# A change to a kernel

A Trainium2 kernel in raw Bass. Each change is traced through the code before it is run; then its result is given, and at the end why.

## The inputs

From the reference program:

~~~python
kernel_name = 'mk_adj_ffn_d2_adj_r2_713ed9'
~~~

The reference program's inputs, by name, type and shape:

~~~text
x: float32 [2048, 128]
adj: int32 [2048, 2048]
L0_gnn_W_gcn: float32 [127, 127]
L0_gnn_W_att: float32 [128, 128]
L0_gnn_a_att: float32 [256, 1]
L0_ffn_weight: float32 [128, 128]
L0_ffn_bias: float32 [128]
L1_gnn_W: float32 [128, 128]
L1_gnn_a: float32 [256, 1]
L1_ffn_Wq_pk: float32 [128, 1024]
L1_ffn_pk_keys: float32 [2, 128, 8, 64]
L1_ffn_Wq: float32 [128, 1024]
L1_ffn_keys_table: float32 [131072, 128]
L1_ffn_values_table: float32 [131072, 128]
L1_ffn_Wo: float32 [1024, 128]
~~~

## The kernel

This version passes the check below. Parts that the changes do not touch are left out, as marked.

~~~python
from contextlib import ExitStack
import concourse.bass as bass
from concourse import mybir
F32 = mybir.dt.float32
BF16 = mybir.dt.bfloat16
I32 = mybir.dt.int32
U32 = mybir.dt.uint32
ALU = mybir.AluOpType
ACT = mybir.ActivationFunctionType
X = mybir.AxisListType.X
P = 128
N = 2048
T = N // P
D = 128
G = 4
GT = T // G
GC = N // G
HEADS = 8
NKEY = 128
TOPK = 16
DK = D // 2
NKV = NKEY * NKEY
QSCALE = float(D) ** -0.5
LN_EPS = 1e-5
MASK_FILL = -9e15
CAUSAL_FILL = -1e30
LOWEST = -3.0e38
ARC_MIN = 1.0 + 1e-7
ARC_ROOT = 4.8828128e-4
NORM2_MIN = 1e-30
MIN_NORM = 1e-15
LNS_EPS = 1e-8
ALPHA = 0.2
RING = 4
QUARTERS = 4
QK = TOPK // QUARTERS
AHEAD = 4
ROW_SLOTS = (3, 6)
OUT_BANKS = ((0, 1, 5, 6), (1, 5, 6))
TURN_BANKS = (2, 3, 4)
GROUPS = [(0, 1), (1, 4), (4, 8), (8, 12), (12, 16)]
GROUP_AT = {13: 0, 23: 1, 43: 2, 58: 3}
QUERY_AT = {15: 0, 25: 1, 37: 2, 50: 3}
SIM_AT = {17: 0, 27: 1, 39: 2, 52: 3}
ELU_AT = {7: 0, 17: 1, 34: 2, 50: 3}
NORM_AT = {10: 0, 20: 1, 37: 2, 55: 3}
BEST_AT = {32: 0, 46: 1, 60: 2}
EARLY_ELU_AT = {28: 0, 44: 1, 60: 2}
WIDE_BANKS = (1, 2, 3, 0)
STAIRS = [(0, 1, 16), (1, 1, 8), (2, 2, 5), (4, 4, 3), (8, 8, 1)]
NCAND = sum(n * w for _, n, w in STAIRS)
class Count:
    def __init__(self):
        self.n = 0
    def one(self):
        self.n += 1
        return 1
def build(nc, x_d, adj_d, wg_d, watt_d, aatt_d, wffn_d, bffn_d, wgat_d, agat_d, wpkq_d, pkk_d, table_d, wo_d, out_d):
    with ExitStack() as ctx:
        def sb(name, shape, dt=F32):
            return ctx.enter_context(nc.sbuf_tensor(name, shape, dt))
        def sem(name):
            return ctx.enter_context(nc.semaphore(name))
        ps = ctx.enter_context(nc.psum_tensor("ps", [P, 8, 512], F32))
        xs = sb("xs", [P, T, D])
        aT = sb("aT", [P, N])
        work = sb("work", [P, 5 * N])
        ring = sb("ring", [P, RING, TOPK, 2 * D])
        staged = sb("staged", [P, 3, N], I32)
        prow = sb("prow", [P, 3, N])
# ... lines 71 to 83 left out
        def prow_of(layer, t):
            s = t % ROW_SLOTS[layer]
            return prow[:, s, :] if s < 3 else stagedf[:, s - 3, :]
        kv = work[:, 0:2 * N].rearrange("p (t c) -> p t c", t=T)
        kT = work[:, 2 * N:3 * N]
        prob = work[:, 3 * N:5 * N].rearrange("p (s n) -> p s n", s=2)
        ident = sb("ident", [P, P])
# ... lines 91 to 117 left out
        qpk = sb("qpk", [P, P])
        qT = sb("qT", [P, 8, P])
        sim = sb("sim", [P, 2, 2 * NKEY])
        simr = sb("simr", [P, 2, NKEY])
        pos = sb("pos", [P, 2, TOPK], U32)
        half = sb("half", [P, 2, 2, TOPK])
        cand = sb("cand", [P, 2, NCAND])
        candr = sb("candr", [P, NCAND])
        best = sb("best", [P, 2, TOPK])
        bpos = sb("bpos", [P, TOPK], U32)
        bposf = sb("bposf", [P, TOPK])
        pick = sb("pick", [P, TOPK, NCAND])
        rowf = sb("rowf", [P, TOPK])
        rows = sb("rows", [P, RING, TOPK], U32)
        nbest = sb("nbest", [P, 2])
        wexp = sb("wexp", [P, 2, TOPK])
        wsum = sb("wsum", [P, 2])
        wrec = sb("wrec", [P, 2])
        wgt = sb("wgt", [P, 4, TOPK])
        hoff = sb("hoff", [P, 1])
        acc = sb("acc", [P, 2, 2 * D])
        fin = sb("fin", [P, 4, D])
        acc_ps = ps[:, 0, 0:2 * D]
        iota_ps = ps[:, 0, 2 * D:2 * D + NCAND]
        cand_ps = ps[:, 0, 3 * D:3 * D + NCAND]
        nmax = sb("nmax", [P, 2])
        psum_row = sb("psum_row", [P, 4])
        prec = sb("prec", [P, 4])
        oT = sb("oT", [P, P])
        in_w, in_wg, in_fold, in_adj = sem("in_w"), sem("in_wg"), sem("in_fold"), [sem(f"in_adj{i}") for i in range(3)]
        in_x = [sem(f"in_x{i}") for i in range(G)]
        fold_full, fold_sb, norm_ok = sem("fold_full"), sem("fold_sb"), sem("norm_ok")
        u_full, u_copied, squares_ok, elu_ok = sem("u_full"), sem("u_copied"), sem("squares_ok"), sem("elu_ok")
        s_raw, s2c_ok, factor_ok, bias_ok = sem("s_raw"), sem("s2c_ok"), sem("factor_ok"), sem("bias_ok")
        abs_full, sig_ok = sem("abs_full"), sem("sig_ok")
        const_pool = sem("const_pool")
        wg_zero, const_ok, sign_ok = sem("wg_zero"), sem("const_ok"), sem("sign_ok")
        staged_free, dve_done = sem("staged_free"), sem("dve_done")
        to_act, from_act = sem("to_act"), sem("from_act")
        rows_ready, tr_full, tr_sb = sem("rows_ready"), sem("tr_full"), sem("tr_sb")
        prep_sb = sem("prep_sb")
        abs_ready, sgn_full, sgn_sb = sem("abs_ready"), sem("sgn_full"), sem("sgn_sb")
        t_ready, v_ready, lr_ready = sem("t_ready"), sem("v_ready"), sem("lr_ready")
        p_ready, p_used, pt_full, pt_sb = sem("p_ready"), sem("p_used"), sem("pt_full"), sem("pt_sb")
        hp_full, hp_free = sem("hp_full"), sem("hp_free")
        h_full, h_sb, s2_full, s2_sb = sem("h_full"), sem("h_sb"), sem("s2_full"), sem("s2_sb")
        bank7_free, act_ln = sem("bank7_free"), sem("act_ln")
        head_in, head_used, wo_in, wo_used = sem("head_in"), sem("head_used"), sem("wo_in"), sem("wo_used")
        qp_full, qp_sb, sim_full, sim_sb, sim_free = sem("qp_full"), sem("qp_sb"), sem("sim_full"), sem("sim_sb"), sem("sim_free")
        best_ready, wexp_ready, rows_full = sem("best_ready"), sem("wexp_ready"), sem("rows_full")
        gathered = [[sem(f"gathered{i}_{q}") for q in range(QUARTERS)] for i in range(RING)]
        slot_free = sem("slot_free")
        kv_full, kt_full, kt_sb = sem("kv_full"), sem("kt_full"), sem("kt_sb")
        s_full, nmax_full, prob_full = sem("s_full"), sem("nmax_full"), sem("prob_full")
        ot_full, ot_sb, proj_full, bank1_free = sem("ot_full"), sem("ot_sb"), sem("proj_full"), sem("bank1_free")
        out_ready, out_done = sem("out_ready"), sem("out_done")
        block = ctx.enter_context(nc.Block())
        @block.sync
        def _(sp):
            x_t = x_d.rearrange("(t p) d -> p t d", p=P)
            for g in range(G):
                sp.dma_start(xs[:, g * GT:(g + 1) * GT, :], x_t[:, g * GT:(g + 1) * GT, :]).then_inc(in_x[g], 16)
            sp.wait_ge(in_fold, 16 * 4)
            sp.wait_ge(in_w, 16 * 3)
            for t in range(T):
                if t >= 3:
                    sp.wait_ge(staged_free, t - 2)
                sp.dma_start(staged[:, t % 3, :], adj_d[t * P:(t + 1) * P, :]).then_inc(in_adj[t % 3], 16)
            def load_head(h):
                sp.dma_start(wpkq[:, :], wpkq_d[h]).then_inc(head_in, 16)
                sp.dma_start(keyd[0:DK, 0:NKEY], pkk_d[h, 0:DK, :]).then_inc(head_in, 16)
                sp.dma_start(keyd[DK:2 * DK, NKEY:2 * NKEY], pkk_d[h, DK:2 * DK, :]).then_inc(head_in, 16)
# ... lines 190 to 206 left out
        def _(pool):
# ... lines 208 to 216 left out
                                    base=0, pattern=[[-1, P]], channel_multiplier=1).then_inc(const_pool, 1)
            nc.gpsimd.iota(iota[:, :], pattern=[[1, NCAND]], base=0, channel_multiplier=0,
                           allow_small_or_imprecise_dtypes=True).then_inc(const_pool, 1)
            pool.wait_ge(const_pool, 7)
            pool.sem_inc(const_ok, 1)
            for g in range(G):
                pool.wait_ge(norm_ok, G + g + 1)
                part = xs[:, g * GT:(g + 1) * GT, :]
                nc.gpsimd.tensor_tensor(part, part, bffn[:, :].unsqueeze(1).to_broadcast([P, GT, D]), ALU.add).then_inc(bias_ok, 1)
            def gather(t):
                pool.wait_ge(rows_full, 1)
                pool.sem_inc(rows_full, -1)
                pool.wait_ge(slot_free, 1)
                pool.sem_inc(slot_free, -1)
                for k in range(TOPK):
                    nc.gpsimd.indirect_dma_start(
                        ring[:, t % RING, k, :], None, table_d,
                        bass.IndirectOffsetOnAxis(ap=rows[:, t % RING, k:k + 1], axis=0),
                    ).then_inc(gathered[t % RING][k // QK], 16)
            with pool.Fori(0, HEADS):
                for t in range(T):
                    gather(t)
        @block.vector
        def _(dve):
            v = nc.vector
            c = Count()
            S = [sc[:, i, :] for i in range(24)]
            def bc(a, w):
                return a.unsqueeze(2).to_broadcast([P, T, w])
            def ask():
                dve.wait_ge(from_act, 1)
                dve.sem_inc(from_act, -1)
            def moments(lo, hi):
                for t in range(lo, hi):
                    v.bn_stats(stats[:, t, :], xs[:, t, :]).then_inc(dve_done, c.one())
            def variance(lo, hi):
                dve.wait_ge(dve_done, c.n)
                for t in range(lo, hi):
                    v.bn_aggr(mv[:, t, :], stats[:, t, :]).then_inc(dve_done, c.one())
                dve.wait_ge(dve_done, c.n)
                v.tensor_scalar(S[0][:, lo:hi], mv[:, lo:hi, 1], LN_EPS, None, ALU.add).then_inc(to_act, 1)
            def inverse(lo, hi):
                var, tmp, r = S[0][:, lo:hi], S[1][:, lo:hi], S[2][:, lo:hi]
                ask()
                v.tensor_tensor(tmp, var, r, ALU.mult).then_inc(dve_done, c.one())
                dve.wait_ge(dve_done, c.n)
                v.tensor_tensor(tmp, tmp, r, ALU.mult).then_inc(dve_done, c.one())
                dve.wait_ge(dve_done, c.n)
                v.tensor_scalar(tmp, tmp, -0.5, 1.5, ALU.mult, ALU.add).then_inc(dve_done, c.one())
                dve.wait_ge(dve_done, c.n)
                v.tensor_tensor(r, r, tmp, ALU.mult).then_inc(dve_done, c.one())
                dve.wait_ge(dve_done, c.n)
            def normalize(lo, hi):
                for t in range(lo, hi):
                    ins = v.tensor_scalar(xn[:, t, :], xs[:, t, :], mv[:, t, 0:1], S[2][:, t:t + 1],
                                         ALU.subtract, ALU.mult)
                    if t % GT == GT - 1:
                        ins.then_inc(norm_ok, 1)
                    else:
                        ins.then_inc(dve_done, c.one())
            for h in range(2):
# ... lines 278 to 286 left out
            dve.wait_ge(norm_ok, G)
            v.tensor_scalar(S[5], xn[:, :, 0], ARC_MIN, None, ALU.max).then_inc(dve_done, c.one())
            dve.wait_ge(dve_done, c.n)
            v.tensor_scalar(S[6], S[5], 1.0, None, ALU.subtract).then_inc(dve_done, c.one())
            dve.wait_ge(dve_done, c.n)
            v.scalar_tensor_tensor(S[4], S[5], 1.0, S[6], ALU.add, ALU.mult).then_inc(dve_done, c.one())
            dve.wait_ge(in_w, 16 * 3)
            v.scalar_tensor_tensor(wabs[:, :], wffn[:, :], -1.0, wffn[:, :], ALU.mult, ALU.max).then_inc(dve_done, c.one())
            dve.wait_ge(dve_done, c.n)
            v.tensor_scalar(wabs[:, :], wabs[:, :], LNS_EPS, None, ALU.add).then_inc(prep_sb, 1)
            dve.wait_ge(squares_ok, G)
            v.tensor_scalar(S[3], S[3], NORM2_MIN, None, ALU.max).then_inc(to_act, 1)
            def tangent_squares(g):
                dve.wait_ge(u_full, g + 1)
                v.tensor_copy(s2b[:, g * GC:(g + 1) * GC], ps[:, g, :]).then_inc(u_copied, 1)
                dve.wait_ge(u_copied, g + 1)
                for i in range(GT):
                    t = g * GT + i
                    v.tensor_tensor_reduce(hB[:, t, 1:D], s2t[:, t, 1:D], s2t[:, t, 1:D], 1.0, 0.0,
                                           ALU.mult, ALU.add, S[10][:, t:t + 1]).then_inc(dve_done, c.one())
# ... lines 307 to 319 left out
            dve.wait_ge(dve_done, c.n)
            v.tensor_scalar(S[15], S[15], NORM2_MIN, None, ALU.max).then_inc(to_act, 1)
            dve.wait_ge(s_raw, 1)
            v.tensor_copy(sraw[:, :, :], ps[:, 0, 0:2 * T].rearrange("p (t k) -> p t k", t=T)).then_inc(dve_done, c.one())
# ... lines 324 to 331 left out
            v.tensor_tensor(S[12], S[11], S[11], ALU.mult).then_inc(to_act, 1)
            v.tensor_scalar(S[22], S[11], MIN_NORM, None, ALU.max).then_inc(dve_done, c.one())
            v.tensor_tensor(S[23], S[13], S[10], ALU.mult).then_inc(dve_done, c.one())
            dve.wait_ge(dve_done, c.n)
# ... lines 336 to 338 left out
            ask()
            v.tensor_scalar(S[6], S[1], ARC_MIN, None, ALU.max).then_inc(dve_done, c.one())
            dve.wait_ge(dve_done, c.n)
            v.scalar_tensor_tensor(S[7], S[11], ARC_ROOT, S[6], ALU.max, ALU.add).then_inc(to_act, 1)
# ... lines 343 to 345 left out
            def columns():
                for g in range(G):
                    dve.wait_ge(s2_full, 1)
                    dve.sem_inc(s2_full, -1)
                    v.tensor_copy(s2b[:, g * GC:(g + 1) * GC], ps[:, WIDE_BANKS[g], :]).then_inc(dve_done, c.one())
                dve.wait_ge(dve_done, c.n)
                dve.sem_inc(s2_sb, 1)
# ... lines 353 to 355 left out
            def masked(layer, t):
# ... lines 357 to 375 left out
                else:
# ... lines 377 to 380 left out
                    dve.wait_ge(dve_done, c.n)
                    v.tensor_scalar(nb[:, col], mm[:, col], -1.0, None, ALU.mult).then_inc(dve_done, c.one())
                    if t % RING == RING - 1:
                        dve.sem_inc(slot_free, 1)
            def leaky(t):
                dve.wait_ge(v_ready, 1)
                dve.sem_inc(v_ready, -1)
                row = prow_of(1, t)
                v.scalar_tensor_tensor(row, row, ALPHA, row, ALU.mult, ALU.max).then_inc(lr_ready, 1)
            def collect(layer, t):
                dve.wait_ge(hp_full, 1)
                dve.sem_inc(hp_full, -1)
                v.reciprocal(rinv[:, t:t + 1], rsum[:, t:t + 1]).then_inc(dve_done, c.one())
                dve.wait_ge(dve_done, c.n)
                v.tensor_scalar(u[:, t, :], ps[:, OUT_BANKS[layer][t % len(OUT_BANKS[layer])], 0:D], rinv[:, t:t + 1], None, ALU.mult).then_inc(dve_done, c.one())
                dve.wait_ge(dve_done, c.n)
                dve.sem_inc(hp_free, 1)
            def rows_done(layer):
                dve.wait_ge(p_used, ROW_SLOTS[layer])
                dve.sem_inc(p_used, -ROW_SLOTS[layer])
            def early_elu_in(g):
                cols = slice(g * GC, (g + 1) * GC)
                v.tensor_scalar(hT[:, cols], uf[:, cols], 0.0, None, ALU.min).then_inc(to_act, 1)
            def early_elu_out(g):
                cols = slice(g * GC, (g + 1) * GC)
                ask()
                v.scalar_tensor_tensor(uf[:, cols], hT[:, cols], -1.0, uf[:, cols], ALU.add, ALU.max).then_inc(elu_ok, 1)
# ... lines 408 to 424 left out
            def elu_in(g):
                lo, hi = GROUPS[g]
                v.tensor_scalar(fin[:, 0:hi - lo, :], u[:, lo:hi, :], 0.0, None, ALU.min).then_inc(to_act, 1)
            def elu_out(g):
                lo, hi = GROUPS[g]
# ... lines 430 to 440 left out
                dve.wait_ge(dve_done, c.n)
                v.tensor_scalar(S[0][:, lo:hi], mv[:, lo:hi, 1], LN_EPS, None, ALU.add).then_inc(to_act, 1)
            def normal(g):
                lo, hi = GROUPS[g]
# ... lines 445 to 462 left out
            dve.wait_ge(squares_ok, 2 * G + 2)
            v.tensor_scalar(S[4], S[3], 1.0, None, ALU.add).then_inc(dve_done, c.one())
            dve.wait_ge(dve_done, c.n)
            v.tensor_scalar(S[3], S[3], NORM2_MIN, None, ALU.max).then_inc(to_act, 1)
            ask()
            v.tensor_scalar(S[6], S[8], ARC_MIN, None, ALU.max).then_inc(dve_done, c.one())
            dve.wait_ge(dve_done, c.n)
            v.scalar_tensor_tensor(S[13], S[7], ARC_ROOT, S[6], ALU.max, ALU.add).then_inc(to_act, 1)
# ... lines 471 to 489 left out
            dve.wait_ge(squares_ok, 2 * G + 4)
            v.tensor_scalar(S[3], S[3], NORM2_MIN, None, ALU.max).then_inc(to_act, 1)
            ask()
            v.reciprocal(S[20], S[17]).then_inc(dve_done, c.one())
# ... lines 494 to 514 left out
            for g in range(G):
                cols = slice(g * GC, (g + 1) * GC)
                dve.wait_ge(abs_full, g + 1)
                v.tensor_scalar(hT[:, cols], hT[:, cols], LNS_EPS, None, ALU.add).then_inc(abs_ready, 1)
            for g in range(G):
                cols = slice(g * GC, (g + 1) * GC)
# ... lines 521 to 538 left out
            def settle():
                dve.wait_ge(dve_done, c.n)
            def find_start(t):
                s = t % 2
                dve.wait_ge(sim_sb, 1)
                dve.sem_inc(sim_sb, -1)
                dve.sem_inc(sim_free, 1)
                v.max(half[:, 0, 0, 0:8], sim[:, s, 0:NKEY])
                v.max(half[:, 1, 0, 0:8], sim[:, s, NKEY:2 * NKEY]).then_inc(dve_done, c.one())
            def find_replace(t):
                s = t % 2
                for p in range(2):
                    one = sim[:, s, p * NKEY:(p + 1) * NKEY]
                    v.match_replace(simr[:, p, :], half[:, p, 0, 0:8], one, LOWEST)
                    v.max_index(pos[:, p, 0:8], half[:, p, 0, 0:8], one)
            def find_second(t):
                for p in range(2):
                    v.max(half[:, p, 0, 8:16], simr[:, p, :])
            def find_index(t):
                for p in range(2):
                    v.max_index(pos[:, p, 8:16], half[:, p, 0, 8:16], simr[:, p, :])
            def find_rows(t):
                v.tensor_copy(half[:, 0, 1, :], pos[:, 0, :])
                v.tensor_scalar(half[:, 1, 1, :], pos[:, 1, :], float(NKEY), hoff[:, 0:1], ALU.mult, ALU.add)
            def find_pairs(t):
                at = 0
                for i0, n, w in STAIRS:
                    out = cand[:, :, at:at + n * w].rearrange("p c (i j) -> p c i j", i=n)
                    first = half[:, 0, :, i0:i0 + n].unsqueeze(3).to_broadcast([P, 2, n, w])
                    second = half[:, 1, :, 0:w].unsqueeze(2).to_broadcast([P, 2, n, w])
                    v.tensor_tensor(out, first, second, ALU.add)
                    at += n * w
            def find_best(t):
                v.tensor_copy(cand_ps, cand[:, 1, :])
                v.max(best[:, t % 2, 0:8], cand[:, 0, :])
            def find_best_replace(t):
                v.match_replace(candr[:, :], best[:, t % 2, 0:8], cand[:, 0, :], LOWEST)
                v.max_index(bpos[:, 0:8], best[:, t % 2, 0:8], cand[:, 0, :])
                v.tensor_scalar(nbest[:, t % 2:t % 2 + 1], best[:, t % 2, 0:1], -1.0, None, ALU.mult)
            def find_best_second(t):
                v.max(best[:, t % 2, 8:16], candr[:, :]).then_inc(best_ready, 1)
            def find_best_index(t):
                v.tensor_copy(bposf[:, 0:8], bpos[:, 0:8])
                v.max_index(bpos[:, 8:16], best[:, t % 2, 8:16], candr[:, :]).then_inc(dve_done, c.one())
            def look_up_1(t):
                v.tensor_copy(bposf[:, 8:16], bpos[:, 8:16]).then_inc(dve_done, c.one())
            def look_up_2(t):
                v.tensor_tensor(pick[:, :, :], bposf[:, :].unsqueeze(2).to_broadcast([P, TOPK, NCAND]),
                                iota_ps.unsqueeze(1).to_broadcast([P, TOPK, NCAND]), ALU.is_equal).then_inc(dve_done, c.one())
            def look_up_3(t):
                v.tensor_tensor(pick[:, :, :], pick[:, :, :],
                                cand_ps.unsqueeze(1).to_broadcast([P, TOPK, NCAND]), ALU.mult).then_inc(dve_done, c.one())
            def look_up_4(t):
                v.tensor_reduce(rowf[:, :], pick[:, :, :], X, ALU.add).then_inc(dve_done, c.one())
            def look_up_5(t):
                v.tensor_copy(rows[:, t % RING, :], rowf[:, :]).then_inc(rows_full, 1)
            def weigh_1(t):
                dve.wait_ge(wexp_ready, 1)
                dve.sem_inc(wexp_ready, -1)
                v.reciprocal(wrec[:, t % 2:t % 2 + 1], wsum[:, t % 2:t % 2 + 1])
            def weigh_2(t):
                v.tensor_scalar(wgt[:, t % 4, :], wexp[:, t % 2, :], wrec[:, t % 2:t % 2 + 1], None, ALU.mult)
            def sum_rows(t, k):
                row, w = ring[:, t % RING, k, :], wgt[:, t % 4, k:k + 1]
                if k == 0:
                    return v.tensor_scalar(acc_ps, row, w, None, ALU.mult)
                out = acc_ps if k < TOPK - 1 else kv[:, t, :] if t > 0 else acc[:, 0, :]
                return v.scalar_tensor_tensor(out, row, w, acc_ps, ALU.mult, ALU.add)
            def score_max(t):
                dve.wait_ge(s_full, 1)
                dve.sem_inc(s_full, -1)
                v.reduce_max(nmax[:, t % 2:t % 2 + 1],
                             ps[:, 4:8, :].rearrange("p b n -> p (b n)")[:, 0:(t + 1) * P], X,
                             negate=True).then_inc(nmax_full, 1)
            def add_out_1(t):
                dve.wait_ge(proj_full, 1)
                dve.sem_inc(proj_full, -1)
                v.reciprocal(prec[:, t % 4:t % 4 + 1], psum_row[:, t % 4:t % 4 + 1])
            def add_out_2(t):
                if t == T - 1:
                    dve.sem_inc(wo_used, 1)
                v.scalar_tensor_tensor(xs[:, t, :], ps[:, 1, P:2 * P], prec[:, t % 4:t % 4 + 1], xs[:, t, :],
                                       ALU.mult, ALU.add).then_inc(bank1_free, 1)
            def landed(h, t, q):
                dve.wait_ge(gathered[t % RING][q], h * (16 * QK * (T // RING)) + 16 * QK * (t // RING + 1))
            def sum_even(t, k):
                sum_rows(t, k).then_inc(dve_done, c.one())
            def sum_odd(t, k):
                settle()
                sum_rows(t, k).then_inc(dve_done, c.one())
                settle()
            def find_halves(t):
                find_start(t)
                if t == 0:
                    v.tensor_copy(iota_ps, iota[:, :])
                settle()
                for f in (find_replace, find_second, find_index):
                    f(t)
                    v.drain()
            def find_all(t):
                for f in (find_rows, find_pairs, find_best, find_best_replace, find_best_second):
                    f(t)
                    v.drain()
                for f in (find_best_index, look_up_1, look_up_2, look_up_3, look_up_4):
                    f(t)
                    settle()
                look_up_5(t)
            def step(h, t, first, last):
                a = (t + AHEAD) % T
                find = not (last and t >= T - AHEAD)
                prev = not (first and t == 0)
                out = not (first and t < 2)
                weigh = not (last and t >= T - AHEAD + 1)
                if t == T - AHEAD and find:
                    v.tensor_scalar(hoff[:, :], hoff[:, :], float(NKV), None, ALU.add)
                if find:
                    find_start(a)
                settle()
                if last and t == T - 1:
                    score_max(t - 1)
                landed(h, t, 0)
                sum_even(t, 0)
# ... lines 661 to 670 left out
                if find:
                    find_second(a)
                if prev and (t - 1) % T < 8:
                    score_max((t - 1) % T)
                sum_odd(t, 3)
                landed(h, t, 1)
                sum_even(t, 4)
                if find:
                    find_index(a)
                if prev and (t - 1) % T >= 8 and not (last and t == T - 1):
                    score_max((t - 1) % T)
                sum_odd(t, 5)
                sum_even(t, 6)
# ... lines 684 to 689 left out
                sum_even(t, 8)
                if find:
                    find_pairs(a)
                if weigh:
                    weigh_2((t + AHEAD - 1) % T)
                sum_odd(t, 9)
                sum_even(t, 10)
                if find:
                    find_best(a)
                sum_odd(t, 11)
                landed(h, t, 3)
                sum_even(t, 12)
                if find:
                    find_best_replace(a)
                sum_odd(t, 13)
                sum_even(t, 14)
                if find:
                    find_best_second(a)
                settle()
                if t == 0:
                    sum_rows(t, TOPK - 1).then_inc(dve_done, c.one())
                    settle()
                else:
                    sum_rows(t, TOPK - 1).then_inc(kv_full, 1)
                    v.drain()
                dve.sem_inc(slot_free, 1)
                if find:
                    find_best_index(a)
                    settle()
                    look_up_1(a)
                    settle()
                    look_up_2(a)
                    settle()
                    look_up_3(a)
                    settle()
                    look_up_4(a)
                    settle()
                    look_up_5(a)
                if last and t == T - 1:
                    settle()
                    dve.sem_inc(out_ready, 1)
            def weigh(t):
                weigh_1(t)
                v.drain()
                weigh_2(t)
            dve.sem_inc(sim_free, 1)
# ... lines 736 to 790 left out
            elu_out(4)
            normal(4)
            settle()
            dve.sem_inc(dve_done, -c.n)
            c.n = 0
            for t in range(T):
                step(0, t, True, False)
            settle()
            dve.sem_inc(dve_done, -c.n)
            c.n = 0
            with dve.Fori(1, HEADS - 1) as h:
                for t in range(T):
                    step(h, t, False, False)
                settle()
                dve.sem_inc(dve_done, -c.n)
                c.n = 0
            for t in range(T):
                step(HEADS - 1, t, False, True)
            score_max(T - 1)
            add_out_1(T - 2)
            v.drain()
            add_out_2(T - 2)
            add_out_1(T - 1)
            v.drain()
            v.scalar_tensor_tensor(xs[:, T - 1, :], ps[:, 1, P:2 * P], prec[:, 3:4], xs[:, T - 1, :],
                                   ALU.mult, ALU.add).then_inc(out_ready, 1)
        @block.scalar
        def _(act):
            s = nc.scalar
            S = [sc[:, i, :] for i in range(24)]
            act.wait_ge(wg_zero, 1)
            act.dma_start(wcat[1:D, 1:D], wg_d).then_inc(in_wg, 16)
            act.dma_start(watt[:, :], watt_d).then_inc(in_fold, 16)
            act.dma_start(wgat[:, :], wgat_d).then_inc(in_fold, 16)
            act.dma_start(avec[:, 0, :], aatt_d).then_inc(in_fold, 16)
            act.dma_start(avec[:, 1, :], agat_d).then_inc(in_fold, 16)
            act.dma_start(wffn[:, :], wffn_d).then_inc(in_w, 16)
            act.dma_start(bffn[0:64, :], bffn_d.partition_broadcast(64)).then_inc(in_w, 16)
            act.dma_start(bffn[64:P, :], bffn_d.partition_broadcast(64)).then_inc(in_w, 16)
            def answer(out, in_, func, scale=1.0):
                act.wait_ge(to_act, 1)
                act.sem_inc(to_act, -1)
                s.activation(out, in_, func, scale=scale).then_inc(from_act, 1)
            def turned(reader):
                for g in range(G):
                    act.wait_ge(tr_full, 1)
                    act.sem_inc(tr_full, -1)
                    s.activation(aT[:, g * GC:(g + 1) * GC], ps[:, g, :], ACT.Copy).then_inc(reader, 1)
            def after_ln(out, ln, scale):
                act.wait_ge(act_ln, 1)
                act.sem_inc(act_ln, -1)
                return s.activation(out, ln, ACT.Exp, scale=scale)
            def root(out, ln, in_, bias=0.0):
                act.wait_ge(to_act, 1)
                act.sem_inc(to_act, -1)
                s.activation(ln, in_, ACT.Ln, bias=bias).then_inc(act_ln, 1)
                after_ln(out, ln, 0.5).then_inc(from_act, 1)
            def norm_root(lo, hi):
                act.wait_ge(to_act, 1)
                act.sem_inc(to_act, -1)
                s.activation(S[1][:, lo:hi], S[0][:, lo:hi], ACT.Ln).then_inc(act_ln, 1)
                after_ln(S[2][:, lo:hi], S[1][:, lo:hi], -0.5).then_inc(from_act, 1)
            def norm_roots():
                for h in range(2):
                    norm_root(h * T // 2, (h + 1) * T // 2)
            def sinh_parts(x):
                act.wait_ge(to_act, 1)
                act.sem_inc(to_act, -1)
                s.activation(S[16], x, ACT.Ln).then_inc(act_ln, 1)
                after_ln(S[17], S[16], 0.5).then_inc(act_ln, 1)
                act.wait_ge(act_ln, 1)
                act.sem_inc(act_ln, -1)
                s.activation(S[18], S[17], ACT.Exp)
                s.activation(S[19], S[17], ACT.Exp, scale=-1.0).then_inc(from_act, 1)
            def turned(g):
                act.wait_ge(tr_full, 1)
                act.sem_inc(tr_full, -1)
                s.activation(aT[:, g * GC:(g + 1) * GC], ps[:, g, :], ACT.Copy).then_inc(tr_sb, 1)
            def squares(g, of, out, to):
                for i in range(GT):
                    t = g * GT + i
                    ins = s.activation(to[:, t, 1:D], of(t), ACT.Square, accum_out=out[:, t:t + 1])
                ins.then_inc(squares_ok, 1)
# ... lines 874 to 908 left out
            def attend(layer):
                def turned_probs(n):
                    act.wait_ge(pt_full, 1)
                    act.sem_inc(pt_full, -1)
                    s.activation(ptg[:, n % 3, :], ps[:, TURN_BANKS[n % 3], :], ACT.Copy).then_inc(pt_sb, 1)
                def add_s1(t):
                    act.wait_ge(t_ready, 1)
                    act.sem_inc(t_ready, -1)
                    row = prow_of(1, t)
                    s.activation(row, row, ACT.Identity, bias=s1[:, t:t + 1]).then_inc(v_ready, 1)
                def probs(t):
                    row = prow_of(layer, t)
                    if layer == 0:
                        act.wait_ge(t_ready, 1)
                        act.sem_inc(t_ready, -1)
                    else:
                        act.wait_ge(lr_ready, 1)
                        act.sem_inc(lr_ready, -1)
                    s.activation(row, row, ACT.Exp, bias=nb[:, t:t + 1],
                                 accum_out=rsum[:, t:t + 1]).then_inc(p_ready, 1)
# ... lines 929 to 952 left out
                for t in range(T):
# ... lines 954 to 960 left out
                    beside(4 * t + 2)
                    if layer == 1 and t + 4 < T:
                        add_s1(t + 4)
                    turned_probs(4 * t + 3)
                    beside(4 * t + 3)
            def elu_exp(g):
                lo, hi = GROUPS[g]
                answer(fin[:, 0:hi - lo, :], fin[:, 0:hi - lo, :], ACT.Exp)
            def early_exp(g):
                cols = slice(g * GC, (g + 1) * GC)
                answer(hT[:, cols], hT[:, cols], ACT.Exp)
            def group_out(g):
                lo, hi = GROUPS[g]
                act.wait_ge(tr_full, 1)
                act.sem_inc(tr_full, -1)
                s.activation(aT[:, lo * P:hi * P], ps[:, 7, 0:(hi - lo) * P], ACT.Copy).then_inc(bank7_free, 1)
            def query_out():
                act.wait_ge(qp_full, 1)
                act.sem_inc(qp_full, -1)
                s.activation(qpk[:, :], ps[:, 7, 0:P], ACT.Copy).then_inc(qp_sb, 1)
            def sim_out(t):
                act.wait_ge(sim_full, 1)
                act.sem_inc(sim_full, -1)
                s.activation(sim[:, t % 2, :], ps[:, 7, 2 * P:4 * P], ACT.Copy).then_inc(sim_sb, 1)
                s.activation(qT[:, t % 8, :], ps[:, 7, P:2 * P], ACT.Copy, scale=QSCALE).then_inc(bank7_free, 1)
            def exp_best(t):
                act.wait_ge(best_ready, 1)
                act.sem_inc(best_ready, -1)
                s.activation(wexp[:, t % 2, :], best[:, t % 2, :], ACT.Exp, bias=nbest[:, t % 2:t % 2 + 1],
                             accum_out=wsum[:, t % 2:t % 2 + 1]).then_inc(wexp_ready, 1)
# ... lines 991 to 1030 left out
            query_out()
            sim_out(AHEAD)
            def project_out(t):
                act.wait_ge(qp_full, 1)
                act.sem_inc(qp_full, -1)
                s.activation(qpk[:, :], ps[:, 2, 0:P], ACT.Copy)
                s.activation(qT[:, t % 8, :], ps[:, 2, P:2 * P], ACT.Copy, scale=QSCALE).then_inc(qp_sb, 1)
                act.wait_ge(sim_full, 1)
                act.sem_inc(sim_full, -1)
                if t == T - 1:
                    act.sem_inc(head_used, 1)
                s.activation(sim[:, t % 2, :], ps[:, 3, 0:2 * P], ACT.Copy).then_inc(sim_sb, 1)
            def softmax(t):
                act.wait_ge(nmax_full, 1)
                act.sem_inc(nmax_full, -1)
                L = (t + 1) * P
                s.activation(prob[:, t % 2, 0:L], ps[:, 4:8, :].rearrange("p b n -> p (b n)")[:, 0:L], ACT.Exp,
                             bias=nmax[:, t % 2:t % 2 + 1], accum_out=psum_row[:, t % 4:t % 4 + 1]).then_inc(prob_full, 1)
            def turned_out(t, parity):
                for b in range(t // 4 + 1):
                    n = min(4, t + 1 - 4 * b)
                    act.wait_ge(pt_full, 1)
                    act.sem_inc(pt_full, -1)
                    s.activation(pts[:, (parity + b) % 2, 0:n * P], ps[:, 2 + (parity + b) % 2, 0:n * P],
                                 ACT.Copy).then_inc(pt_sb, 1)
                act.wait_ge(ot_full, 1)
                act.sem_inc(ot_full, -1)
                s.activation(oT[:, :], ps[:, 1, 0:P], ACT.Copy).then_inc(ot_sb, 1)
            def key_out(t):
                act.wait_ge(kt_full, 1)
                act.sem_inc(kt_full, -1)
                s.activation(kT[:, t * P:(t + 1) * P], ps[:, 2, 0:P], ACT.Copy).then_inc(kt_sb, 1)
            def step(t, first, last):
                if not (last and t >= T - AHEAD + 1):
                    exp_best((t + AHEAD - 1) % T)
                if not (last and t >= T - AHEAD - 1):
                    project_out((t + AHEAD + 1) % T)
                if t == 1:
                    key_out(0)
                if last and t == T - 1:
                    softmax(t - 1)
                    key_out(t)
                    turned_out(t - 1, PARITY[t - 1])
                    return
                if not (first and t == 0):
                    softmax((t - 1) % T)
                    turned_out((t - 1) % T, PARITY[(t - 1) % T])
                if t > 0:
                    key_out(t)
            for t in range(T):
                step(t, True, False)
            with act.Fori(1, HEADS - 1):
                for t in range(T):
                    step(t, False, False)
            for t in range(T):
                step(t, False, True)
            softmax(T - 1)
            turned_out(T - 1, PARITY[T - 1])
        @block.tensor
        def _(pe):
            m = nc.tensor
            def turn(g, passes):
                pe.wait_ge(norm_ok, passes * G + g + 1)
                for i in range(GT):
                    ins = m.transpose(ps[:, g, i * P:(i + 1) * P], xn[:, g * GT + i, :], ident[:, :])
                ins.then_inc(tr_full, 1)
# ... lines 1097 to 1100 left out
            pe.wait_ge(fold_sb, 1)
            m.matmul(ps[:, 5, 0:P], fold[:, 0, :], watt[:, :], start=True, stop=True)
            m.matmul(ps[:, 5, P:2 * P], watt[:, :], fold[:, 0, :], start=True, stop=True)
            m.transpose(ps[:, 5, 2 * P:3 * P], wgat[:, :], ident[:, :]).then_inc(fold_full, 1)
            def tangent(g):
                pe.wait_ge(tr_sb, 1)
                pe.sem_inc(tr_sb, -1)
                for i in range(GT):
                    t = g * GT + i
                    ins = m.matmul(ps[:, g, i * P:(i + 1) * P], aT[:, t * P:(t + 1) * P], wg, start=True, stop=True)
                ins.then_inc(u_full, 1)
            turn(0, 0)
            pe.wait_ge(fold_sb, 2)
            for layer in range(2):
                ins = m.matmul(ps[:, 6, 2 * layer:2 * layer + 2], fold[:, 1 + layer, :], avec[:, layer, :], start=True, stop=True)
            ins.then_inc(fold_full, 1)
            for g in range(1, G):
# ... lines 1118 to 1121 left out
            for t in range(T):
                ins = m.matmul(ps[:, 4 + t // GT, t % GT * P:(t % GT + 1) * P], aT[:, t * P:(t + 1) * P], wga, start=True, stop=True)
            ins.then_inc(h_full, 1)
            pe.wait_ge(u_copied, 1)
            for t in range(T):
                ins = m.matmul(ps[:, 0, 2 * t:2 * t + 2], aT[:, t * P:(t + 1) * P], w12[:, 0, :], start=True, stop=True)
            ins.then_inc(s_raw, 1)
            def widen(g):
                for i in range(GT):
                    t = g * GT + i
                    ins = m.matmul(ps[:, WIDE_BANKS[g], i * P:(i + 1) * P], s2c[:, t:t + 1].to_broadcast([P, P]), ident[:, :],
                                   start=True, stop=True)
                ins.then_inc(s2_full, 1)
            def operands_ready():
                pe.wait_ge(h_sb, G)
                pe.sem_inc(h_sb, -G)
                pe.wait_ge(s2_sb, 1)
                pe.sem_inc(s2_sb, -1)
# ... lines 1140 to 1143 left out
            def attend(layer):
                blocks = [(t, b) for t in range(T) for b in range(T // 4)]
                banks = len(OUT_BANKS[layer])
                def turn_probs(n):
                    t, b = blocks[n]
                    if b == 0:
                        pe.wait_ge(p_ready, 1)
                        pe.sem_inc(p_ready, -1)
                    row = prow_of(layer, t)
                    for i in range(4):
                        j = 4 * b + i
                        ins = m.transpose(ps[:, TURN_BANKS[n % 3], i * P:(i + 1) * P], row[:, j * P:(j + 1) * P], ident[:, :])
                    ins.then_inc(pt_full, 1)
                def sum_probs(n):
                    t, b = blocks[n]
                    if b == 0 and t >= banks:
                        pe.wait_ge(hp_free, 1)
                        pe.sem_inc(hp_free, -1)
# ... lines 1162 to 1186 left out
            def group(g):
                lo, hi = GROUPS[g]
                pe.wait_ge(rows_ready, 1)
                pe.sem_inc(rows_ready, -1)
                if g > 0:
                    pe.wait_ge(bank7_free, 1)
                    pe.sem_inc(bank7_free, -1)
                for i in range(hi - lo):
                    ins = m.transpose(ps[:, 7, i * P:(i + 1) * P], fin[:, i, :], ident[:, :])
                ins.then_inc(tr_full, 1)
            def query(t):
                if t == 0:
                    pe.wait_ge(head_in, 48)
                    pe.sem_inc(head_in, -48)
                pe.wait_ge(bank7_free, 1)
                pe.sem_inc(bank7_free, -1)
                pe.wait_ge(sim_free, 1)
                pe.sem_inc(sim_free, -1)
                cols = aT[:, t * P:(t + 1) * P]
                m.matmul(ps[:, 7, 0:P], wpkq[:, 0:D], cols, start=True, stop=True)
                m.matmul(ps[:, 7, P:2 * P], wpkq[:, D:2 * D], cols, start=True, stop=True).then_inc(qp_full, 1)
            def similar():
                pe.wait_ge(qp_sb, 1)
                pe.sem_inc(qp_sb, -1)
                m.matmul(ps[:, 7, 2 * P:4 * P], qpk[:, :], keyd[:, :], start=True, stop=True).then_inc(sim_full, 1)
            attend(0)
            for g in range(G):
# ... lines 1214 to 1216 left out
            for g in range(G):
                pe.wait_ge(abs_ready, 1)
                pe.sem_inc(abs_ready, -1)
                for i in range(GT):
                    t = g * GT + i
                    ins = m.matmul(ps[:, 4 + g, i * P:(i + 1) * P], sgT[:, t * P:(t + 1) * P], wsgn[:, :],
                                   start=True, stop=True)
                for i in range(GT):
                    t = g * GT + i
                    ins = m.matmul(ps[:, g, i * P:(i + 1) * P], hT[:, t * P:(t + 1) * P], wabs[:, :], start=True, stop=True)
                ins.then_inc(sgn_full, 1)
            for g in range(G):
                turn(g, 2)
            for g in range(G):
                pe.wait_ge(tr_sb, 1)
                pe.sem_inc(tr_sb, -1)
                for i in range(GT):
                    t = g * GT + i
                    ins = m.matmul(ps[:, 7, 2 * t:2 * t + 2], aT[:, t * P:(t + 1) * P], w12[:, 1, :], start=True, stop=True)
            ins.then_inc(s_raw, 1)
            def rows_out(g):
                for i in range(GT):
                    t = g * GT + i
                    ins = m.matmul(ps[:, 4 + g, i * P:(i + 1) * P], aT[:, t * P:(t + 1) * P], wgat[:, :], start=True, stop=True)
                ins.then_inc(h_full, 1)
            rows_out(0)
# ... lines 1243 to 1254 left out
            def project(t):
                if t == 0:
                    pe.wait_ge(head_in, 48)
                    pe.sem_inc(head_in, -48)
                pe.wait_ge(sim_free, 1)
                pe.sem_inc(sim_free, -1)
                cols = aT[:, t * P:(t + 1) * P]
                m.matmul(ps[:, 2, 0:P], wpkq[:, 0:D], cols, start=True, stop=True)
                m.matmul(ps[:, 2, P:2 * P], wpkq[:, D:2 * D], cols, start=True, stop=True).then_inc(qp_full, 1)
                pe.wait_ge(qp_sb, 1)
                pe.sem_inc(qp_sb, -1)
                m.matmul(ps[:, 3, 0:2 * P], qpk[:, :], keyd[:, :], start=True, stop=True).then_inc(sim_full, 1)
            def turn_keys(t):
                pe.wait_ge(kv_full, 1)
                pe.sem_inc(kv_full, -1)
                m.transpose(ps[:, 2, 0:P], kv[:, t, 0:D], ident[:, :]).then_inc(kt_full, 1)
            def scores(t):
                pe.wait_ge(kt_sb, 1)
                pe.sem_inc(kt_sb, -1)
                for at in range(0, t * P, 512):
                    w = min(512, t * P - at)
                    m.matmul(ps[:, 4 + at // 512, 0:w], qT[:, t % 8, :], kT[:, at:at + w], start=True, stop=True)
                own = ps[:, 4 + t // 4, t * P % 512:t * P % 512 + P]
                m.matmul(own, ident[:, :], causal[:, :], start=True, stop=False)
                m.matmul(own, qT[:, t % 8, :], kT[:, t * P:(t + 1) * P], start=False, stop=True).then_inc(s_full, 1)
            def exponentials():
                pe.wait_ge(prob_full, 1)
                pe.sem_inc(prob_full, -1)
            def values(t, parity):
                last = t // 4
                def turn_probs(b):
                    for j in range(4 * b, min(4 * b + 4, t + 1)):
                        ins = m.transpose(ps[:, 2 + (parity + b) % 2, j % 4 * P:(j % 4 + 1) * P],
                                          prob[:, t % 2, j * P:(j + 1) * P], ident[:, :])
                    ins.then_inc(pt_full, 1)
                turn_probs(0)
                pe.wait_ge(bank1_free, 1)
                pe.sem_inc(bank1_free, -1)
                for b in range(last + 1):
                    if b < last:
                        turn_probs(b + 1)
                    pe.wait_ge(pt_sb, 1)
                    pe.sem_inc(pt_sb, -1)
                    for j in range(4 * b, min(4 * b + 4, t + 1)):
                        ins = m.matmul(ps[:, 1, 0:P], kv[:, j, D:2 * D], pts[:, (parity + b) % 2, j % 4 * P:(j % 4 + 1) * P],
                                       start=(j == 0), stop=(j == t))
                ins.then_inc(ot_full, 1)
                if t == 0:
                    pe.wait_ge(wo_in, 16)
                    pe.sem_inc(wo_in, -16)
                pe.wait_ge(ot_sb, 1)
                pe.sem_inc(ot_sb, -1)
                m.matmul(ps[:, 1, P:2 * P], oT[:, :], wo[:, :], start=True, stop=True).then_inc(proj_full, 1)
            def step(t, first, last):
                if not (last and t >= T - AHEAD - 1):
                    project((t + AHEAD + 1) % T)
                if t == 1:
                    turn_keys(0)
                    scores(0)
                if not (first and t == 0):
                    exponentials()
                if last and t == T - 1:
                    turn_keys(t)
                    scores(t)
                    values(t - 1, PARITY[t - 1])
                    return
                if not (first and t == 0):
                    values((t - 1) % T, PARITY[(t - 1) % T])
                if t > 0:
                    turn_keys(t)
                    scores(t)
            for t in range(T):
                step(t, True, False)
            with pe.Fori(1, HEADS - 1):
                for t in range(T):
                    step(t, False, False)
            for t in range(T):
                step(t, False, True)
            exponentials()
            values(T - 1, PARITY[T - 1])
PARITY = [sum(s // 4 + 1 for s in range(t)) % 2 for t in range(T)]
def kernel(x, adj, L0_gnn_W_gcn, L0_gnn_W_att, L0_gnn_a_att, L0_ffn_weight, L0_ffn_bias, L1_gnn_W, L1_gnn_a,
           L1_ffn_Wq_pk, L1_ffn_pk_keys, L1_ffn_Wq, L1_ffn_keys_table, L1_ffn_values_table, L1_ffn_Wo):
# ... lines 1338 to 1359 left out
    args = [nc.dram_tensor(n, a.shape, mybir.dt.from_np(a.dtype), kind="ExternalInput").ap() for n, a in arrays.items()]
    args.append(nc.dram_tensor("out", (N, D), F32, kind="ExternalOutput").ap())
    build(nc, *args)
    r = run_bass_kernel_spmd(nc, [arrays], core_ids=[0])
    return r.results[0]["out"]
~~~

## The check

Each version is built for the chip and then run in the instruction-level simulator with its race detector on. The run must end, and the outputs must be finite and agree with the reference within bounds. A version can fail by a data race, a semaphore race, a deadlock, NaN or inf, wrong values, a read of memory that it has not written, or a refusal by the build. The simulator fills memory that was never written with NaN and refuses most reads of bytes that still belong to an earlier tile. The race detector takes semaphore waits and drains, with what follows from them, as order. Queue order serves between TensorE's matmuls and transposes, except in the row-tile case below; on another engine it does not order a compute instruction's write after an earlier compute instruction's read, whatever the distance. It also counts as data races, when nothing orders them, two engines on one PSUM bank and 32-partition quadrant, reads included; two matmuls from different row tiles of one tiling mode into one bank and quadrant; and two Pool instructions in which different Q7 cores both read or both write the same 16 partitions, the cores being counted from each operand's start partition. A wait on an engine's compute instruction covers its earlier compute instructions. Most reads of SBUF or PSUM bytes last written under another tensor's name are refused, padding included.

## Change 1, to the kernel above

~~~diff
--- before.py
+++ after.py
@@ -141,6 +141,7 @@
         iota_ps = ps[:, 0, 2 * D:2 * D + NCAND]
         cand_ps = ps[:, 0, 3 * D:3 * D + NCAND]
         nmax = sb("nmax", [P, 2])
+        npart = sb("npart", [P, 2])
         psum_row = sb("psum_row", [P, 4])
         prec = sb("prec", [P, 4])
         oT = sb("oT", [P, P])
@@ -166,7 +167,7 @@
         qp_full, qp_sb, sim_full, sim_sb, sim_free = sem("qp_full"), sem("qp_sb"), sem("sim_full"), sem("sim_sb"), sem("sim_free")
         best_ready, wexp_ready, rows_full = sem("best_ready"), sem("wexp_ready"), sem("rows_full")
         gathered = [[sem(f"gathered{i}_{q}") for q in range(QUARTERS)] for i in range(RING)]
-        slot_free = sem("slot_free")
+        slot_free, last_in = sem("slot_free"), sem("last_in")
         kv_full, kt_full, kt_sb = sem("kv_full"), sem("kt_full"), sem("kt_sb")
         s_full, nmax_full, prob_full = sem("s_full"), sem("nmax_full"), sem("prob_full")
         ot_full, ot_sb, proj_full, bank1_free = sem("ot_full"), sem("ot_sb"), sem("proj_full"), sem("bank1_free")
@@ -232,7 +233,7 @@
                     nc.gpsimd.indirect_dma_start(
                         ring[:, t % RING, k, :], None, table_d,
                         bass.IndirectOffsetOnAxis(ap=rows[:, t % RING, k:k + 1], axis=0),
-                    ).then_inc(gathered[t % RING][k // QK], 16)
+                    ).then_inc(last_in if t == T - 1 and k == TOPK - 1 else gathered[t % RING][k // QK], 16)
             with pool.Fori(0, HEADS):
                 for t in range(T):
                     gather(t)
@@ -620,7 +621,8 @@
                 v.scalar_tensor_tensor(xs[:, t, :], ps[:, 1, P:2 * P], prec[:, t % 4:t % 4 + 1], xs[:, t, :],
                                        ALU.mult, ALU.add).then_inc(bank1_free, 1)
             def landed(h, t, q):
-                dve.wait_ge(gathered[t % RING][q], h * (16 * QK * (T // RING)) + 16 * QK * (t // RING + 1))
+                per = [16 * (QK - (q == QUARTERS - 1 and s == T - 1)) for s in range(t % RING, T, RING)]
+                dve.wait_ge(gathered[t % RING][q], h * sum(per) + sum(per[:t // RING + 1]))
             def sum_even(t, k):
                 sum_rows(t, k).then_inc(dve_done, c.one())
             def sum_odd(t, k):
@@ -705,6 +707,8 @@
                 sum_even(t, 14)
                 if find:
                     find_best_second(a)
+                if t == T - 1:
+                    dve.wait_ge(last_in, h * 16 + 16)
                 settle()
                 if t == 0:
                     sum_rows(t, TOPK - 1).then_inc(dve_done, c.one())
@@ -806,7 +810,14 @@
                 c.n = 0
             for t in range(T):
                 step(HEADS - 1, t, False, True)
-            score_max(T - 1)
+            dve.wait_ge(s_full, 1)
+            dve.sem_inc(s_full, -1)
+            v.reduce_max(npart[:, 0:1], ps[:, 4:7, :].rearrange("p b n -> p (b n)"), X, negate=True)
+            dve.wait_ge(s_full, 1)
+            dve.sem_inc(s_full, -1)
+            v.reduce_max(npart[:, 1:2], ps[:, 7, :], X, negate=True)
+            v.drain()
+            v.tensor_tensor(nmax[:, 1:2], npart[:, 0:1], npart[:, 1:2], ALU.min).then_inc(nmax_full, 1)
             add_out_1(T - 2)
             v.drain()
             add_out_2(T - 2)
@@ -1046,8 +1057,10 @@
                 L = (t + 1) * P
                 s.activation(prob[:, t % 2, 0:L], ps[:, 4:8, :].rearrange("p b n -> p (b n)")[:, 0:L], ACT.Exp,
                              bias=nmax[:, t % 2:t % 2 + 1], accum_out=psum_row[:, t % 4:t % 4 + 1]).then_inc(prob_full, 1)
-            def turned_out(t, parity):
+            def turned_out(t, parity, key=None):
                 for b in range(t // 4 + 1):
+                    if key and b == 2:
+                        key_out(key)
                     n = min(4, t + 1 - 4 * b)
                     act.wait_ge(pt_full, 1)
                     act.sem_inc(pt_full, -1)
@@ -1069,8 +1082,7 @@
                     key_out(0)
                 if last and t == T - 1:
                     softmax(t - 1)
-                    key_out(t)
-                    turned_out(t - 1, PARITY[t - 1])
+                    turned_out(t - 1, PARITY[t - 1], t)
                     return
                 if not (first and t == 0):
                     softmax((t - 1) % T)
@@ -1271,16 +1283,21 @@
             def scores(t):
                 pe.wait_ge(kt_sb, 1)
                 pe.sem_inc(kt_sb, -1)
+                past_scores(t)
+                own_scores(t)
+            def past_scores(t):
                 for at in range(0, t * P, 512):
                     w = min(512, t * P - at)
-                    m.matmul(ps[:, 4 + at // 512, 0:w], qT[:, t % 8, :], kT[:, at:at + w], start=True, stop=True)
+                    ins = m.matmul(ps[:, 4 + at // 512, 0:w], qT[:, t % 8, :], kT[:, at:at + w], start=True, stop=True)
+                return ins if t else None
+            def own_scores(t):
                 own = ps[:, 4 + t // 4, t * P % 512:t * P % 512 + P]
                 m.matmul(own, ident[:, :], causal[:, :], start=True, stop=False)
                 m.matmul(own, qT[:, t % 8, :], kT[:, t * P:(t + 1) * P], start=False, stop=True).then_inc(s_full, 1)
             def exponentials():
                 pe.wait_ge(prob_full, 1)
                 pe.sem_inc(prob_full, -1)
-            def values(t, parity):
+            def values(t, parity, key=None):
                 last = t // 4
                 def turn_probs(b):
                     for j in range(4 * b, min(4 * b + 4, t + 1)):
@@ -1291,13 +1308,19 @@
                 pe.wait_ge(bank1_free, 1)
                 pe.sem_inc(bank1_free, -1)
                 for b in range(last + 1):
-                    if b < last:
+                    if b < last and not (key and b == 1):
                         turn_probs(b + 1)
                     pe.wait_ge(pt_sb, 1)
                     pe.sem_inc(pt_sb, -1)
                     for j in range(4 * b, min(4 * b + 4, t + 1)):
                         ins = m.matmul(ps[:, 1, 0:P], kv[:, j, D:2 * D], pts[:, (parity + b) % 2, j % 4 * P:(j % 4 + 1) * P],
                                        start=(j == 0), stop=(j == t))
+                    if key and b == 1:
+                        turn_keys(key)
+                        pe.wait_ge(kt_sb, 1)
+                        pe.sem_inc(kt_sb, -1)
+                        own_scores(key)
+                        turn_probs(b + 1)
                 ins.then_inc(ot_full, 1)
                 if t == 0:
                     pe.wait_ge(wo_in, 16)
@@ -1314,9 +1337,8 @@
                 if not (first and t == 0):
                     exponentials()
                 if last and t == T - 1:
-                    turn_keys(t)
-                    scores(t)
-                    values(t - 1, PARITY[t - 1])
+                    past_scores(t).then_inc(s_full, 1)
+                    values(t - 1, PARITY[t - 1], t)
                     return
                 if not (first and t == 0):
                     values((t - 1) % T, PARITY[(t - 1) % T])
~~~

### Trace

1. Hunks in order.
 - A new SBUF tensor `npart` [P, 2], 8 bytes per partition.
 - A new semaphore `last_in`.
 - Pool: the DMA of t = 15, k = 15 increments `last_in` instead of `gathered[3][3]`.
 - `landed`: thresholds recomputed from the list `per`.
 - DVE `step`: at t = 15, `dve.wait_ge(last_in, h * 16 + 16)` before `settle()` and row 15.
 - DVE tail: `score_max(T - 1)` becomes two `reduce_max` (banks 4 to 6, then bank 7), a drain and a `min` into `nmax[:, 1:2]`, with two waits on `s_full`.
 - ACT: `turned_out` takes `key` and runs `key_out(key)` at b = 2; the last step passes 15.
 - PE: `scores` is split into `past_scores` and `own_scores`; `values` takes `key`; the last step issues `past_scores(15)` with an increment of `s_full`, then `values(14, PARITY[14], 15)`.

2. Gather counts. Slot 3 carries tiles 3, 7, 11 and 15. For q = 3, `per` is [64, 64, 64, 48], sum 240. Pool posts 64, 64, 64, then three DMAs of 16 for tile 15, so 240 per head. At head 0 the waits are 64, 128, 192, 240; at head 1 they are 304 up to 480; at head 7, tile 15, 1680 + 240 = 1920. For every other (slot, q), `per` is four 64s and the old 256 per head returns. `last_in` gets 16 per head, and the wait asks 16, 32, ..., 128. All thresholds equal everything posted so far. The Trainium skill's DMA page warns that two DMAs in flight on one semaphore can fill each other's count. Is a later increment possible before the wait? Tile 3 of the next head needs the `slot_free` that follows step 15, and the next `last_in` comes later still. The counts are therefore exact.

3. Does every ring row have a wait before its reader? At t = 15, `landed(h, t, 3)` covers k = 12, 13, 14, and `last_in` stands before `sum_rows(t, TOPK - 1)`, which reads k = 15. `slot_free` follows that read and a drain. `rows[:, 3, :]`, which the DMA reads as offsets, is rewritten by `look_up_5(a)` at the end of step 15, after the `last_in` wait. Gather 15 needs rows from `look_up_5(15)` in step 11, so the wait hangs on nothing later. Closed.

4. PE at the last step: may banks 4 to 7 be overwritten? `past_scores(15)` writes widths 512, 512, 512, 384 at banks 4, 5, 6, 7. It follows `exponentials()`, whose `prob_full` is posted by `softmax(14)`, the ACT reader; that ran after `nmax_full` from DVE's `score_max(14)`. Both readers are finished. Operands: kT tiles 0 to 14, the last waited for by `kt_sb` in `scores(14)`, and `qT[:, 7, :]`, copied in ACT step 10 before `qp_sb`. The loop has four trips, so `ins` exists; with t = 0 the conditional returns None without reading `ins`, and `scores` ignores it.

5. `values(14, ., 15)`. PARITY[14] sums 4 + 8 + 12 + 8 = 32, so it is 0, and b = 0, 1, 2, 3 use banks 2, 3, 2, 3. PE order: turn 0 (bank 2), wait `bank1_free`, turn 1 (bank 3), wait `pt_sb`, products j 0 to 3, wait `pt_sb`, products 4 to 7, wait `kv_full`, key transpose into bank 2, wait `kt_sb`, `own_scores`, turn 2 (bank 2), turn 3 (bank 3), wait `pt_sb`, products 8 to 11, wait `pt_sb`, products 12 to 14.
 ACT order: copy bank 2, copy bank 3, `key_out(15)` from bank 2, copy bank 2, copy bank 3. The sequences match one for one.

6. Bank hazards in that order. The key transpose reuses bank 2 after two `pt_sb`, so the b = 0 copy is done. Turn 2 reuses it after `kt_sb`, which `key_out` posts. Turn 3 reuses bank 3 after the b = 1 copy's `pt_sb`. Turn 0 follows `kt_sb` of tile 14, and turn 1 follows all `pt_sb` of tile 13. On ACT, `pts` slot 0 is rewritten at b = 2 after a `pt_full` issued behind products 0 to 3, and slot 1 at b = 3 behind products 4 to 7; matmuls complete in program order by the Trainium skill's tensor-engine page. No conflict.

7. Is the open accumulation in bank 1 disturbed? Between products 7 and 8, PE writes only banks 2, 3 and 7, and the Trainium skill's PSUM page limits `first_mm` clearing to the bank written. `own_scores` clears bits in bank 7, while columns 0 to 383 keep their data; its second matmul adds to columns 384 to 511 where the first set bits. Values stay right.

8. Does starting `values(14)` before `kv_full(15)` make a cycle or race? It reads kv tiles 0 to 14, each already ordered by an earlier `kv_full`; DVE writes only `kv[:, 15, :]` meanwhile. It waits for the `bank1_free` of tile 13. The add for tile 13 sits in lines of `step` left out, but its `proj_full` came from PE step 14 and DVE needs nothing from PE step 15 to go on. DVE then reaches `kv_full`, PE the transpose, ACT `key_out`, PE `own_scores`, DVE its second wait. No cycle is seen.

9. Are the two `s_full` increments ambiguous? The increment of `scores(14)` is taken by `score_max(14)` at the top of DVE step 15, before `prob_full` lets PE go on. Next come `past_scores` and `own_scores`, both from PE in order. DVE waits 1, subtracts 1, waits 1, subtracts 1. If both arrive first the value is 2, then 1, and the second wait still needs both. The first wait can be met only once `past_scores` is complete. Closed.

10. The split maximum. The first `reduce_max` reads `ps[:, 4:7, :]`, 1536 columns, while PE may be writing bank 7: a different bank, so no collision. The second reads all 512 columns of bank 7 after `own_scores`; 384 + 128 fill it. With `negate=True` the parts are -max, and their `min` is minus the whole maximum. `v.drain()` orders both `npart` writes before the `tensor_tensor`, whose inputs are SBUF, both from partition 0. `nmax[:, 1:2]` is slot 15 % 2; its previous reader, `softmax(13)`, precedes `prob_full` of tile 14 and hence this write. `nmax_full` covers the earlier DVE reads before ACT's `softmax(15)`.

11. ACT's `kT` write for tile 15 covers columns 1920 to 2047, which `past_scores` does not read; `own_scores` reads them after `kt_sb`. `npart` adds 8 bytes and the total cannot be formed from the printed lines; one more semaphore leaves the count below the 256 on the core, of which some are reserved.

12. No fault was found. The riskiest new access is the `reduce_max` over banks 4 to 6 while PE is still to write bank 7; the slice `ps[:, 4:7, :]` and the second `dve.wait_ge(s_full, 1)` close it. Next is the key transpose into bank 2 inside `values`, closed by the two `pt_sb` waits and by `kt_sb`. The forecast is that the version passes.

Verdict before the run: it passes the check (chance of passing: 90 in 100).

### Result

The version passed the check. It also gave the right result on a Trainium2 chip.

## Why change 1 passed

A near version failed with a data race:

~~~text
PsumBankConflict: PSUM bank conflict (core 0): PE WRITE(ps) and the earlier DVE READ(ps) both use PSUM bank 7, partitions 0-31, and nothing orders them: the earlier instruction is DVE instruction #7170 and engine PE is only synchronized with DVE instructions through #7169.
Prior Instruction I-6447 : DVE TensorReduce out=[dt.float32@npart_set:[[2, 128], [1, 1]]] in=[dt.float32@ps_set+2048:[[4096, 128], [1, 1920]]] op=AluOpType.max axis=AxisListType.X negate=True 
[cut]
~~~

From that version to this one:

~~~diff
--- before.py
+++ after.py
@@ -813,8 +813,8 @@
             dve.wait_ge(s_full, 1)
             dve.sem_inc(s_full, -1)
-            v.reduce_max(npart[:, 0:1], ps[:, 4:8, :].rearrange("p b n -> p (b n)")[:, 0:(T - 1) * P], X, negate=True)
+            v.reduce_max(npart[:, 0:1], ps[:, 4:7, :].rearrange("p b n -> p (b n)"), X, negate=True)
             dve.wait_ge(s_full, 1)
             dve.sem_inc(s_full, -1)
-            v.reduce_max(npart[:, 1:2], ps[:, 7, 3 * P:4 * P], X, negate=True)
+            v.reduce_max(npart[:, 1:2], ps[:, 7, :], X, negate=True)
             v.drain()
             v.tensor_tensor(nmax[:, 1:2], npart[:, 0:1], npart[:, 1:2], ALU.min).then_inc(nmax_full, 1)
~~~

The place most likely to break is PSUM bank 7 in the last step. `past_scores(t).then_inc(s_full, 1)` lets DVE start its first `reduce_max` while PE still has `own_scores(15)` to issue, and that writes `ps[:, 7, 384:512]`. PE waits for `kv_full` and `kt_sb` in between, but DVE posts that `kv_full` before the reduction, so neither orders PE behind it.

In the passing version the first reduction reads `ps[:, 4:7, :]`, banks 4 to 6 only. Bank 7 is read whole, `ps[:, 7, :]`, after the second `dve.wait_ge(s_full, 1)`, which `own_scores` posts.

The near version read `[:, 0:(T - 1) * P]`, 1920 columns: three banks of 512 and 384 columns of bank 7. Its message names that instruction, with `[1, 1920]` and output `npart`, against a PE write in bank 7, and says PE is synchronized only through the DVE instruction before it. The PE write is not named; likely it is the first matmul of `own_scores`. The columns are disjoint, but the PSUM page of the Trainium skill counts two engines on one bank and quadrant as a collision whatever the columns, a measured hardware error. That rule decides the case, and the message agrees. The near version on a chip: not run.

The trace in hindsight. Step 10 decided it: it set the 1536 columns of banks 4 to 6 against PE's later write to bank 7 and put the full read of bank 7 behind the second wait. Step 9 showed that the second wait needs `own_scores`. The recount agrees: 64 + 64 + 64 + 48 = 240, 1680 + 240 = 1920, and 384 + 128 = 512. Step 8 rested partly on left-out lines of DVE `step`, where the add for tile 13 stands; the pass settles in the simulator that no cycle arises, and the chip run gave the right result.

To carry over. When a PSUM reduction is split so that it starts before a later matmul, check that the early read stops at a bank boundary short of the bank that matmul writes, since disjoint columns in one bank and quadrant still collide.
